# A change to a kernel

A Trainium2 kernel in Tile for eight cores. Each change is traced through the code before it is run; then its result is given, and at the end why.

## The inputs

From the reference program:

~~~python
kernel_name = 'mk_conv_seq_d1_conv_nhwc512_91566b'
~~~

The reference program's inputs, by name, type and shape, before any split over the cores:

~~~text
x: bfloat16 [8, 30, 30, 512]
L0_conv_w_q: bfloat16 [512, 512]
L0_conv_b_q: bfloat16 [512]
L0_conv_w_k: bfloat16 [512, 512]
L0_conv_b_k: bfloat16 [512]
L0_conv_w_v: bfloat16 [512, 512]
L0_conv_b_v: bfloat16 [512]
L0_conv_w_o: bfloat16 [512, 512]
L0_conv_b_o: bfloat16 [512]
L0_conv_dist_bias: bfloat16 [60, 8]
L0_conv_dir_bias: bfloat16 [16, 8]
L0_conv_ln1_g: bfloat16 [512]
L0_conv_ln1_b: bfloat16 [512]
L0_conv_w1: bfloat16 [512, 2048]
L0_conv_b1: bfloat16 [2048]
L0_conv_w2: bfloat16 [2048, 512]
L0_conv_b2: bfloat16 [512]
L0_conv_ln2_g: bfloat16 [512]
L0_conv_ln2_b: bfloat16 [512]
~~~

## The kernel

This version passes the check below. Lines that stand in the diff are not repeated here, as marked.

~~~python
import numpy as np
import ml_dtypes
# ... lines 3 to 8 stand in the diff
ALU = mybir.AluOpType
AX = mybir.AxisListType
G = 30
S = G * G
D = 512
NH = 8
DK = 64
FF = 2048
EPS = 1e-5
KT = 120
NKT = 8
SP = KT * NKT
BL = 450
OFF = (0, 128, 256, 322)
# ... lines 23 to 37 stand in the diff
    ri = (ang / (2.0 * np.pi) * 16.0).astype(np.int64) % 16
    ri = np.where((dh == 0) & (dw == 0), 0, ri)
    ok = (np.abs(dh) < G) & (np.abs(dw) < G)
    oh = np.zeros((76, TR, PITCH), np.float32)
    for i in range(TR):
        for j in range(PITCH):
            if ok[i, j]:
                oh[di[i, j], i, j] = 1.0
                oh[60 + ri[i, j], i, j] = 1.0
# ... lines 47 to 317 stand in the diff
~~~

## The check

Each version is built for the chip and then run in the instruction-level simulator with its race detector on. The run must end, and the outputs must be finite and agree with the reference within bounds. A version can fail by a data race, a semaphore race, a deadlock, NaN or inf, wrong values, a read of memory that it has not written, or a refusal by the build. The simulator fills memory that was never written with NaN and refuses most reads of bytes that still belong to an earlier tile. Tile gives a tile its slot at its first write; tiles of one tag take their slots in the order in which the code first writes them, while other ready work may be reordered; a deadlock over slots is found when the kernel is built.

## Change 1, to the kernel above

~~~diff
--- before.py
+++ after.py
@@ -3,6 +3,7 @@
 import concourse.bass as bass
 import concourse.tile as tile
 from concourse import mybir
+from concourse.replica_groups import get_cc_xor_peer_info
 BF = mybir.dt.bfloat16
 F32 = mybir.dt.float32
 AF = mybir.ActivationFunctionType
@@ -23,15 +24,18 @@
 PITCH = 60
 TR = 62
 TN = TR * PITCH
-MR = 43
-ML = MR * PITCH
+ML = 43 * PITCH
+MLQ = 58 * PITCH
+BIAS_MAX = 8.0
+INV_MIN, INV_MAX = 4e-31, 1.1e26
+GOOD = 2 * 128 * 64 + 2 * 76 * NH
 def input_shard_spec():
     return {"x": (("core_a", "core_b", "hbm"), None, None, None)}
-def _one_hot_bias_table():
+def _one_hot_bias_table(sign):
     a = np.arange(TR)[:, None]
     b = np.arange(PITCH)[None, :]
-    dh = a - 29 + 0 * b
-    dw = b - 29 + 0 * a
+    dh = sign * (a - 29) + 0 * b
+    dw = sign * (b - 29) + 0 * a
     dist = np.sqrt(dh.astype(np.float64) ** 2 + dw.astype(np.float64) ** 2)
     di = np.minimum(dist.astype(np.int64), 59)
     ang = np.arctan2(dh.astype(np.float64), dw.astype(np.float64)) + np.pi
@@ -47,271 +51,420 @@
     return oh.reshape(76, TN).astype(ml_dtypes.bfloat16)
 def kernel(tc, ins, outs):
     nc = tc.nc
-    x = ins["x"].rearrange("b h w d -> (b h w) d")
-    out = outs[0].rearrange("b h w d -> b (h w) d")
-    W = {k[len("L0_conv_"):]: v for k, v in ins.items() if k != "x"}
-    onehot_d = nc.inline_tensor(_one_hot_bias_table(), "bias_onehot")
-    ident_d = nc.inline_tensor(np.eye(128, dtype=np.float32).astype(ml_dtypes.bfloat16), "ident128")
-    tab_d = nc.dram_tensor("bias_exp_table", [NH, TN], BF)
-    land_d = nc.dram_tensor("landing", [8, 8, 128, D], BF)
-    def bcast(v, n):
-        h = v[:]
-        return bass.AP(h.tensor, h.offset, [[0, n], [1, D]])
-    def colvec(v, n):
-        return v[:].rearrange("(n p) -> p n", p=128)
     with (
         tc.sbuf_pool(name="const", bufs=1) as cp,
         tc.sbuf_pool(name="big", bufs=1) as bp,
         tc.sbuf_pool(name="lap", bufs=1) as lp,
-        tc.sbuf_pool(name="mbuf", bufs=2) as mp,
-        tc.sbuf_pool(name="pbuf", bufs=3) as pp,
+        tc.sbuf_pool(name="lap2", bufs=1) as l2,
         tc.sbuf_pool(name="work", bufs=2) as wp,
         tc.sbuf_pool(name="small", bufs=4) as sp,
         tc.psum_pool(name="psS", bufs=2) as psS,
         tc.psum_pool(name="psC", bufs=2) as psC,
         tc.psum_pool(name="psM", bufs=2) as psM,
+        tc.manual_schedule(engines={mybir.EngineType.PE, mybir.EngineType.SP}),
     ):
-        ident = cp.tile([128, 128], BF, name="ident")
-        nc.sync.dma_start(ident[:], ident_d[:])
-        xs = lp.tile([KT, NKT, D], BF, name="xs", offset=0)
-        for t in range(0, 6, 2):
-            nc.sync.dma_start(xs[:, t:t + 2, :], x[t * KT:(t + 2) * KT, :].rearrange("(t p) d -> p t d", p=KT))
-        nc.sync.dma_start(xs[:, 6, :], x[6 * KT:7 * KT, :])
-        nc.sync.dma_start(xs[0:60, 7, :], x[7 * KT:S, :])
-        wq = lp.tile([128, 4, D], BF, name="wq", offset=24576)
-        wk = lp.tile([128, 4, D], BF, name="wk", offset=28672)
-        wv = lp.tile([128, 4, D], BF, name="wv", offset=32768)
-        wo = bp.tile([128, 4, D], BF, name="wo")
-        for t_, n_ in ((wq, "w_q"), (wk, "w_k")):
-            nc.scalar.dma_start(t_[:], W[n_][:, :].rearrange("(k p) n -> p k n", p=128))
-        tabs = cp.tile([76, NH], BF, name="tabs")
-        nc.scalar.dma_start(tabs[0:60, :], W["dist_bias"][:, :])
-        nc.scalar.dma_start(tabs[60:76, :], W["dir_bias"][:, :])
-        oh = lp.tile([76, TN], BF, name="oh", offset=8192)
-        nc.scalar.dma_start(oh[:], onehot_d[:])
-        nc.scalar.dma_start(wv[:], W["w_v"][:, :].rearrange("(k p) n -> p k n", p=128))
-        def vec128(name, n):
-            raw = cp.tile([128, n], BF, name=name + "_r")
-            nc.gpsimd.dma_start(raw[:], colvec(W[name], n))
-            v = cp.tile([128, n], F32, name=name + "_c")
-            nc.gpsimd.tensor_copy(v[:], raw[:])
-            return v
-        def row128(name):
-            v = cp.tile([128, D], BF, name=name + "_b")
-            nc.gpsimd.dma_start(v[:], bcast(W[name], 128))
-            return v
-        bq = vec128("b_q", 4)
-        bk = vec128("b_k", 4)
-        bv = row128("b_v")
-        bqs = cp.tile([128, 4], F32, name="bqs")
-        nc.gpsimd.tensor_scalar_mul(bqs[:], bq[:], 0.125)
-        KE = bp.tile([128, NH, SP], BF, name="KE")
-        nc.gpsimd.memset(KE[:], 0.0)
-        VA = bp.tile([KT, NKT, NH, DK + 1], BF, name="VA")
-        nc.vector.memset(VA[:, 7, :, :], 0.0)
-        nc.vector.memset(VA[:, 0:7, :, DK:DK + 1], 1.0)
-        nc.vector.memset(VA[0:60, 7, :, DK:DK + 1], 1.0)
-        bo = row128("b_o")
-        g1 = vec128("ln1_g", 4)
-        b1l = vec128("ln1_b", 4)
-        bf1 = vec128("b1", 16)
-        g1r, b1r, b2r = row128("ln1_g"), row128("ln1_b"), row128("b2")
-        g2r, b2l = row128("ln2_g"), row128("ln2_b")
-        b12 = cp.tile([128, D], BF, name="b12")
-        nc.gpsimd.tensor_tensor(b12[:], b1r[:], b2r[:], ALU.add)
-        epsm = cp.tile([128, 1], F32, name="epsm")
-        nc.gpsimd.memset(epsm[:], -0.5)
-        ones = cp.tile([KT, KT], F32, name="ones")
-        nc.vector.memset(ones[:], -1.0 / KT)
-        xr = bp.tile([128, 8, D], BF, name="xr")
-        xT = lp.tile([128, 4, S], BF, name="xT", offset=36864)
+        _body(tc, nc, ins, outs, cp, bp, lp, l2, wp, sp, psS, psC, psM)
+def _body(tc, nc, ins, outs, cp, bp, lp, l2, wp, sp, psS, psC, psM):
+    x = ins["x"].rearrange("b h w d -> (b h w) d")
+    out = outs[0].rearrange("b h w d -> b (h w) d")
+    W = {k[len("L0_conv_"):]: v for k, v in ins.items() if k != "x"}
+    onehot_d = nc.inline_tensor(_one_hot_bias_table(1), "bias_onehot")
+    onehot_q_d = nc.inline_tensor(_one_hot_bias_table(-1), "bias_onehot_by_query")
+    ident_d = nc.inline_tensor(np.eye(128, dtype=np.float32).astype(ml_dtypes.bfloat16), "ident128")
+    tab_d = nc.dram_tensor("bias_exp_table", [NH, TN], BF)
+    tabq_d = nc.dram_tensor("bias_table_by_query", [NH, TN], F32)
+    ctx_d = nc.dram_tensor("ctx_rows", [S, D], BF)
+    ident = cp.tile([128, 128], BF, name="ident")
+    nc.scalar.dma_start(ident[:], ident_d[:])
+    xs = lp.tile([KT, NKT, D], BF, name="xs", offset=0)
+    for t in range(0, 6, 2):
+        nc.sync.dma_start(xs[:, t:t + 2, :], x[t * KT:(t + 2) * KT, :].rearrange("(t p) d -> p t d", p=KT))
+    nc.sync.dma_start(xs[:, 6, :], x[6 * KT:7 * KT, :])
+    nc.sync.dma_start(xs[0:60, 7, :], x[7 * KT:S, :])
+    def weight(pool, name, n, **kw):
+        w = pool.tile([128, W[name].shape[0] // 128, n], BF, name="t_" + name, **kw)
+        return w, W[name][:, :].rearrange("(k p) n -> p k n", p=128)
+    wq, wq_d = weight(lp, "w_q", D, offset=24576)
+    wk, wk_d = weight(lp, "w_k", D, offset=28672)
+    wv, wv_d = weight(lp, "w_v", D, offset=32768)
+    wo, wo_d = weight(bp, "w_o", D)
+    w1, w1_d = weight(bp, "w1", FF)
+    oh = lp.tile([76, TN], BF, name="oh", offset=8192)
+    nc.scalar.dma_start(wq[:], wq_d)
+    tabs = cp.tile([76, NH], BF, name="tabs")
+    nc.scalar.dma_start(tabs[0:60, :], W["dist_bias"][:, :])
+    nc.scalar.dma_start(tabs[60:76, :], W["dir_bias"][:, :])
+    nc.scalar.dma_start(wk[:], wk_d)
+    nc.sync.dma_start(oh[:], onehot_d[:])
+    nc.sync.dma_start(wv[:], wv_d)
+    def colvec(v):
+        return v[:].rearrange("(n p) -> p n", p=128)
+    def vec128(name, n, eng):
+        raw = cp.tile([128, n], BF, name=name + "_r")
+        eng.dma_start(raw[:], colvec(W[name]))
+        v = cp.tile([128, n], F32, name=name + "_c")
+        nc.gpsimd.tensor_copy(v[:], raw[:])
+        return v
+    def row128(name, eng):
+        v = cp.tile([128, D], BF, name=name + "_b")
+        h = W[name][:]
+        eng.dma_start(v[:], bass.AP(h.tensor, h.offset, [[0, 128], [1, D]]))
+        return v
+    bq = vec128("b_q", 4, nc.gpsimd)
+    bk = vec128("b_k", 4, nc.gpsimd)
+    bv = row128("b_v", nc.gpsimd)
+    bqs = cp.tile([128, 4], F32, name="bqs")
+    nc.gpsimd.tensor_scalar_mul(bqs[:], bq[:], 0.125)
+    KE = l2.tile([128, NH, SP], BF, name="KE", offset=0)
+    Q = l2.tile([128, 4, S], BF, name="Q", offset=15360)
+    VA = l2.tile([KT, NKT, NH, DK + 1], BF, name="VA", offset=22560)
+    for p in range(4):
+        nc.vector.memset(KE[64:128, 2 * p, :], 0.0)
+        nc.vector.memset(KE[0:64, 2 * p + 1, :], 0.0)
+        nc.vector.memset(KE[0:64, 2 * p, S:SP], 0.0)
+        nc.vector.memset(KE[64:128, 2 * p + 1, S:SP], 0.0)
+    nc.gpsimd.memset(VA[:, 7, :, :], 0.0)
+    nc.gpsimd.memset(VA[:, 0:7, :, DK:DK + 1], 1.0)
+    nc.gpsimd.memset(VA[0:60, 7, :, DK:DK + 1], 1.0)
+    powm = cp.tile([128, 1], F32, name="powm")
+    nc.gpsimd.memset(powm[:], -0.5)
+    ones = cp.tile([KT, KT], F32, name="ones")
+    nc.vector.memset(ones[:], -1.0 / KT)
+    xT = lp.tile([128, 4, S], BF, name="xT", offset=36864)
+    for t in range(NKT):
+        n = KT if t < 7 else 60
+        ps = psM.tile([128, 4, 128], BF, name="ps_t", tag="mm")
+        for k in range(4):
+            nc.tensor.transpose(ps[:, k, 0:n], xs[0:n, t, k * 128:(k + 1) * 128], ident[0:n, 0:n])
+        dst, src = xT[:, :, t * KT:t * KT + n], ps[:, :, 0:n]
+        if t % 2 == 0:
+            nc.vector.tensor_copy(dst, src)
+        else:
+            nc.scalar.activation(dst, src, AF.Copy)
+    nshift = cp.tile([KT, NH], F32, name="nshift")
+    def proj_q(p, b):
+        c = slice(b * BL, (b + 1) * BL)
+        ps = psM.tile([128, 512], F32, name="ps_q", tag="mm")
+        for k in range(4):
+            nc.tensor.matmul(ps[:, 0:BL], wq[:, k, p * 128:(p + 1) * 128], xT[:, k, c], start=(k == 0), stop=(k == 3))
+        if p == 0:
+            nc.scalar.activation(Q[:, p, c], ps[:, 0:BL], AF.Identity, bias=bqs[:, p:p + 1], scale=0.125)
+        else:
+            nc.vector.tensor_scalar(Q[:, p, c], ps[:, 0:BL], 0.125, bqs[:, p:p + 1], ALU.mult, ALU.add)
+    def proj_k(p, b):
+        c = slice(b * BL, (b + 1) * BL)
+        ps = psM.tile([128, 512], F32, name="ps_k", tag="mm")
+        for k in range(4):
+            nc.tensor.matmul(ps[:, 0:BL], wk[:, k, p * 128:(p + 1) * 128], xT[:, k, c], start=(k == 0), stop=(k == 3))
+        nc.vector.tensor_scalar_add(KE[0:64, 2 * p, c], ps[0:64, 0:BL], bk[0:64, p:p + 1])
+        if p == 0:
+            nc.scalar.activation(KE[64:128, 2 * p + 1, c], ps[64:128, 0:BL], AF.Identity, bias=bk[64:128, p:p + 1])
+        else:
+            nc.vector.tensor_scalar_add(KE[64:128, 2 * p + 1, c], ps[64:128, 0:BL], bk[64:128, p:p + 1])
+    top = {}
+    def shift_max(p):
+        top[p] = sp.tile([KT, 2], F32, name="cs", tag="cs")
+        ps = psM.tile([128, 2, 128], F32, name="ps_e", tag="mm")
+        for e in range(2):
+            nc.tensor.matmul(ps[0:KT, e, :], KE[:, 2 * p + e, KT:2 * KT], Q[:, p, 0:128], start=True, stop=True)
+        nc.vector.tensor_reduce(top[p][:], ps[0:KT, :, :], AX.X, ALU.max)
+    def shift_mean(p):
+        ps = psM.tile([128, 512], F32, name="ps_c", tag="mm")
+        nc.tensor.matmul(ps[0:KT, 0:2], ones[:], top[p][:], start=True, stop=True)
+        nc.vector.tensor_copy(nshift[:, 2 * p:2 * p + 2], ps[0:KT, 0:2])
+    def v_tile(t):
+        n = KT if t < 7 else 60
+        ps = psM.tile([128, 512], F32, name="ps_v", tag="mm")
+        for k in range(4):
+            nc.tensor.matmul(ps[0:n, :], xT[:, k, t * KT:t * KT + n], wv[:, k, :], start=(k == 0), stop=(k == 3))
+        nc.vector.tensor_tensor(VA[0:n, t, :, 0:DK], ps[0:n, :].rearrange("p (h d) -> p h d", h=NH),
+                                bv[0:n, :].rearrange("p (h d) -> p h d", h=NH), ALU.add)
+    te = lp.tile([NH, TN], BF, name="te", offset=16384)
+    def bias_table(c):
+        ps = psS.tile([128, 2, 512], F32, name="ps_b", tag="s")
+        for s in range(2):
+            o = (2 * c + s) * 465
+            nc.tensor.matmul(ps[0:NH, s, 0:465], tabs[:], oh[:, o:o + 465], start=True, stop=True)
+        nc.scalar.activation(te[:, 2 * c * 465:(2 * c + 2) * 465].rearrange("h (s n) -> h s n", s=2),
+                             ps[0:NH, :, 0:465], AF.Exp)
+    proj_q(0, 0)
+    proj_k(0, 0)
+    for c in range(4):
+        bias_table(c)
+    nc.sync.dma_start(tab_d[:], te[:])
+    shift_max(0)
+    proj_q(0, 1)
+    proj_k(0, 1)
+    shift_mean(0)
+    th = tab_d[:]
+    def bias_tile(h, b):
+        m = l2.tile([KT, ML], BF, name="M", tag="M", offset=30880, bufs=4)
+        first = 15 * PITCH * (1 - b)
+        nc.sync.dma_start(m[:], bass.AP(th.tensor, th.offset + h * TN + first, [[PITCH, 4], [1, G], [1, ML]]))
+        return m
+    RL = cp.tile([128, 16, 4], F32, name="RL")
+    def part(b, h, u, P, m):
+        ps = psS.tile([128, 2, 512], F32, name="ps_s", tag="s")
+        for s in range(2):
+            t = 2 * u + s
+            nc.tensor.matmul(ps[0:KT, s, 0:BL], KE[:, h, t * KT:(t + 1) * KT], Q[:, h // 2, b * BL:(b + 1) * BL],
+                             start=True, stop=True)
+        pv = P[:, 2 * u:2 * u + 2, :]
+        nc.scalar.activation(pv, ps[0:KT, :, 0:BL], AF.Exp, bias=nshift[:, h:h + 1])
+        o0 = (8 * u + 14) * PITCH + 29
+        mv = bass.AP(m.tensor, m.offset + o0, [list(m.ap[0]), [4 * PITCH, 2], [-PITCH, 15], [-1, G]])
+        p4 = pv.rearrange("p s (a c) -> p s a c", c=G)
+        nc.vector.tensor_tensor(p4, p4, mv, ALU.mult)
+    ctx = bp.tile([128, 8, D], BF, name="ctx")
+    pend = []
+    def drain_one():
+        C, b, h, P, i = pend.pop(0)
+        if C[0] is None:
+            C[0] = psC.tile([128, 4, DK + 1], F32, name="C", tag="c")
+        o = OFF[i]
+        c = C[0]
         for t in range(NKT):
-            n = KT if t < 7 else 60
-            ps = psM.tile([128, 4, 128], BF, name="ps_t", tag="mm")
+            nc.tensor.matmul(c[:, i, :], P[:, t, o:o + 128], VA[:, t, h, :], start=(t == 0), stop=(t == NKT - 1))
+        if i == 3:
+            r = RL[:, b * 8 + h, :]
+            nc.vector.reciprocal(r, c[:, :, DK])
+            rb = bass.AP(r.tensor, r.offset, [list(r.ap[0]), list(r.ap[1]), [0, DK]])
+            nc.vector.tensor_tensor(ctx[:, 4 * b:4 * b + 4, h * DK:(h + 1) * DK], c[:, :, 0:DK], rb, ALU.mult)
+    def layer_norm_stats(y):
+        st = sp.tile([128, 6], F32, name="st", tag="st")
+        nc.vector.bn_stats(st[:], y)
+        mv = sp.tile([128, 2], F32, name="mv", tag="mv")
+        nc.vector.bn_aggr(mv[:], st[:])
+        rs = sp.tile([128, 1], F32, name="rs", tag="rs")
+        nc.gpsimd.tensor_scalar_add(rs[:], mv[:, 1:2], EPS)
+        nc.gpsimd.tensor_tensor(rs[:], rs[:], powm[:], ALU.pow)
+        return mv, rs
+    z1 = bp.tile([128, 8, D], BF, name="z1")
+    res = bp.tile([128, 8, D], BF, name="res")
+    aT = bp.tile([128, 4, S], BF, name="aT")
+    xr = bp.tile([128, 8, D], BF, name="xr")
+    cTs = {}
+    def oproj_t(j, eng=None):
+        ps = psM.tile([128, 4, 128], BF, name="ps_ct", tag="mm")
+        for k in range(4):
+            nc.tensor.transpose(ps[:, k, :], ctx[:, j, k * 128:(k + 1) * 128], ident[:])
+        cTs[j] = wp.tile([128, 4, 128], BF, name="cT", tag="cT")
+        if eng is nc.vector:
+            nc.vector.tensor_copy(cTs[j][:], ps[:])
+        else:
+            nc.scalar.activation(cTs[j][:], ps[:], AF.Copy)
+    def oproj_m(j):
+        cT = cTs.pop(j)
+        ps = psM.tile([128, 512], F32, name="ps_o", tag="mm")
+        for k in range(4):
+            nc.tensor.matmul(ps[:], cT[:, k, :], wo[:, k, :], start=(k == 0), stop=(k == 3))
+        y = wp.tile([128, D], F32, name="y", tag="y")
+        nc.vector.tensor_tensor(y[:], ps[:], xr[:, j, :], ALU.add)
+        mv, rs = layer_norm_stats(y[:])
+        nc.vector.tensor_scalar(z1[:, j, :], y[:], mv[:, 0:1], rs[:], ALU.subtract, ALU.mult)
+    def residual(b):
+        for j in range(4 * b, 4 * b + 4):
+            nc.gpsimd.tensor_tensor(res[:, j, :], z1[:, j, :], vecs["g1r"][:], ALU.mult)
+            nc.gpsimd.tensor_tensor(res[:, j, :], res[:, j, :], vecs["b12"][:], ALU.add)
+    def to_features(b):
+        for k in range(4):
+            ps = psC.tile([128, 512], BF, name="ps_at", tag="c")
+            for i, o in enumerate(OFF):
+                nc.tensor.transpose(ps[:, o:o + 128], z1[:, 4 * b + i, k * 128:(k + 1) * 128], ident[:])
+            nc.vector.tensor_scalar(aT[:, k, b * BL:(b + 1) * BL], ps[:, 0:BL], vecs["g1"][:, k:k + 1],
+                                    vecs["b1l"][:, k:k + 1], ALU.mult, ALU.add)
+    def ffn1(b, hT, f):
+        ps = psS.tile([128, 2, 512], F32, name="ps_h", tag="s")
+        for e in range(2):
             for k in range(4):
-                nc.tensor.transpose(ps[:, k, 0:n], xs[0:n, t, k * 128:(k + 1) * 128], ident[0:n, 0:n])
-            dst, src = xT[:, :, t * KT:t * KT + n], ps[:, :, 0:n]
-            if t % 2 == 0:
-                nc.vector.tensor_copy(dst, src)
-            else:
-                nc.scalar.activation(dst, src, AF.Copy)
-        Q = bp.tile([128, 4, S], BF, name="Q")
-        def proj_qk(p):
-            ps = psS.tile([128, 2, 512], F32, name="ps_q", tag="s")
-            for b in range(2):
-                for k in range(4):
-                    nc.tensor.matmul(ps[:, b, 0:BL], wq[:, k, p * 128:(p + 1) * 128], xT[:, k, b * BL:(b + 1) * BL],
-                                     start=(k == 0), stop=(k == 3))
-            nc.scalar.activation(Q[:, p, :].rearrange("q (b n) -> q b n", b=2), ps[:, :, 0:BL], AF.Identity,
-                                 bias=bqs[:, p:p + 1], scale=0.125)
-            ps = psS.tile([128, 2, 512], F32, name="ps_k", tag="s")
-            for b in range(2):
-                for k in range(4):
-                    nc.tensor.matmul(ps[:, b, 0:BL], wk[:, k, p * 128:(p + 1) * 128], xT[:, k, b * BL:(b + 1) * BL],
-                                     start=(k == 0), stop=(k == 3))
-            nc.vector.tensor_scalar_add(KE[0:64, 2 * p, 0:S].rearrange("q (b n) -> q b n", b=2), ps[0:64, :, 0:BL], bk[0:64, p:p + 1])
-            nc.scalar.activation(KE[64:128, 2 * p + 1, 0:S].rearrange("q (b n) -> q b n", b=2), ps[64:128, :, 0:BL], AF.Identity,
-                                 bias=bk[64:128, p:p + 1])
-        def bias_table():
-            te = lp.tile([NH, TN], BF, name="te", offset=16384)
-            for c in range(4):
-                ps = psS.tile([128, 2, 512], F32, name="ps_b", tag="s")
+                nc.tensor.matmul(ps[:, e, 0:BL], w1[:, k, (f + e) * 128:(f + e + 1) * 128], aT[:, k, b * BL:(b + 1) * BL],
+                                 start=(k == 0), stop=(k == 3))
+            nc.scalar.activation(hT[:, f + e, :], ps[:, e, 0:BL], AF.Gelu, bias=vecs["bf1"][:, f + e:f + e + 1])
+    def ffn2(hT, j):
+        o = OFF[j % 4]
+        ps = psM.tile([128, 512], F32, name="ps_f", tag="mm")
+        for f in range(16):
+            nc.tensor.matmul(ps[:], hT[:, f, o:o + 128], w2[:, f, :], start=(f == 0), stop=(f == 15))
+        y = wp.tile([128, D], F32, name="y2", tag="y")
+        nc.vector.tensor_tensor(y[:], ps[:], res[:, j, :], ALU.add)
+        mv, rs = layer_norm_stats(y[:])
+        z = wp.tile([128, D], BF, name="z2", tag="z2")
+        nc.vector.tensor_scalar(z[:], y[:], mv[:, 0:1], rs[:], ALU.subtract, ALU.mult)
+        nc.vector.tensor_tensor(z[:], z[:], vecs["g2r"][:], ALU.mult)
+        fin = wp.tile([128, D], BF, name="fin", tag="fin", bufs=4)
+        nc.vector.tensor_tensor(fin[:], z[:], vecs["b2l"][:], ALU.add)
+        return fin
+    vecs = {}
+    def load_vecs():
+        for k_, n in (("bo", "b_o"), ("g1r", "ln1_g"), ("b1r", "ln1_b"), ("b2", "b2"), ("g2r", "ln2_g"), ("b2l", "ln2_b")):
+            vecs[k_] = row128(n, nc.sync)
+        vecs["g1"] = vec128("ln1_g", 4, nc.sync)
+        vecs["b1l"] = vec128("ln1_b", 4, nc.sync)
+        vecs["bf1"] = vec128("b1", 16, nc.sync)
+        vecs["b12"] = cp.tile([128, D], BF, name="b12")
+        nc.gpsimd.tensor_tensor(vecs["b12"][:], vecs["b1r"][:], vecs["b2"][:], ALU.add)
+    def load_xr(b):
+        for i, o in enumerate(OFF):
+            j = 4 * b + i
+            nc.sync.dma_start(xr[:, j, :], x[b * BL + o:b * BL + o + 128, :])
+            nc.gpsimd.tensor_tensor(xr[:, j, :], xr[:, j, :], vecs["bo"][:], ALU.add)
+    units = [(0, 0), (1, 0), (0, 1), (1, 1)] + [(h, 0) for h in range(2, 8)] + [(h, 1) for h in range(2, 8)]
+    fill = {}
+    def at(n, f, *a):
+        fill.setdefault(n, []).append((f, a))
+    for t in range(8):
+        at(t // 2, v_tile, t)
+    for p, ns in ((1, (4, 6, 8, 10, 12, 13)), (2, (14, 16, 18, 20, 22, 23)), (3, (24, 26, 28, 30, 32, 33))):
+        for n, (f, a) in zip(ns, ((proj_q, (p, 0)), (proj_k, (p, 0)), (proj_q, (p, 1)), (proj_k, (p, 1)),
+                                  (shift_max, (p,)), (shift_mean, (p,)))):
+            at(n, f, *a)
+    for i in range(4):
+        at(46 + 3 * i, oproj_t, i)
+        at(47 + 3 * i, oproj_m, i)
+    w2 = None
+    Ms = {}
+    for n in range(4):
+        Ms[n] = bias_tile(*units[n])
+    load_vecs()
+    nc.sync.dma_start(wo[:], wo_d)
+    nc.sync.dma_start(w1[:], w1_d)
+    for n, (h, b) in enumerate(units):
+        if n not in Ms:
+            Ms[n] = bias_tile(h, b)
+        if n == 6:
+            load_xr(0)
+        if n == 10:
+            w2, w2_d = weight(lp, "w2", D, offset=24576)
+            nc.sync.dma_start(w2[:], w2_d)
+            load_xr(1)
+        P = l2.tile([KT, NKT, BL], BF, name="P", tag="P", offset=51776, bufs=3)
+        C = [None]
+        for u in range(4):
+            part(b, h, u, P, Ms[n][:])
+            if pend:
+                drain_one()
+            for f, a in fill.pop(4 * n + u, ()):
+                f(*a)
+        pend.extend((C, b, h, P, i) for i in range(4))
+    to_features(0)
+    while pend:
+        drain_one()
+    good = cp.tile([128, 4], F32, name="good")
+    nc.gpsimd.memset(good[:], 0.0)
+    junk = cp.tile([128, 64], BF, name="junk")
+    one1 = cp.tile([128, 1], F32, name="one1")
+    nc.gpsimd.memset(one1[:], 1.0)
+    for c, (v, lim, op) in enumerate(((tabs[:], -BIAS_MAX, ALU.is_ge), (tabs[:], BIAS_MAX, ALU.is_le),
+                                      (RL[:].rearrange("p a b -> p (a b)"), INV_MIN, ALU.is_ge),
+                                      (RL[:].rearrange("p a b -> p (a b)"), INV_MAX, ALU.is_le))):
+        np_, nf = v.shape
+        nc.vector.tensor_scalar(junk[0:np_, 0:nf], v, lim, None, op, ALU.add, accum_out=good[0:np_, c:c + 1])
+    def exact_attention():
+        ohq = lp.tile([76, TN], BF, name="ohq", offset=14432)
+        nc.sync.dma_start(ohq[:], onehot_q_d[:])
+        tq = l2.tile([NH, TN], F32, name="tq", offset=51776)
+        for c in range(4):
+            ps = psS.tile([128, 2, 512], F32, name="ps_bq", tag="s")
+            for s in range(2):
+                o = (2 * c + s) * 465
+                nc.tensor.matmul(ps[0:NH, s, 0:465], tabs[:], ohq[:, o:o + 465], start=True, stop=True)
+            nc.vector.tensor_copy(tq[:, 2 * c * 465:(2 * c + 2) * 465].rearrange("h (s n) -> h s n", s=2),
+                                  ps[0:NH, :, 0:465])
+        nc.sync.dma_start(tabq_d[:], tq[:])
+        tqh = tabq_d[:]
+        mq = l2.tile([KT, MLQ], F32, name="mq", offset=30880)
+        sc = l2.tile([KT, S], F32, name="sc", offset=44800)
+        pr = l2.tile([KT, S], BF, name="pr", offset=48416)
+        pT = l2.tile([KT, NKT, KT], BF, name="pT", offset=66688)
+        cf = l2.tile([KT, NKT, DK], BF, name="cf", offset=68640)
+        for h in range(NH):
+            nc.sync.dma_start(mq[:], bass.AP(tqh.tensor, tqh.offset + h * TN, [[PITCH, 4], [1, G], [1, MLQ]]))
+            for t in range(NKT):
+                n = KT if t < 7 else 60
+                q = slice(t * KT, t * KT + n)
+                ps = psS.tile([128, 2, 512], F32, name="ps_x", tag="s")
                 for s in range(2):
-                    o = (2 * c + s) * 465
-                    nc.tensor.matmul(ps[0:NH, s, 0:465], tabs[:], oh[:, o:o + 465], start=True, stop=True)
-                nc.scalar.activation(te[:, 2 * c * 465:(2 * c + 2) * 465].rearrange("h (s n) -> h s n", s=2),
-                                     ps[0:NH, :, 0:465], AF.Exp)
-            nc.sync.dma_start(tab_d[:], te[:])
-        bias_table()
-        th = tab_d[:]
-        def bias_tile(b, p):
-            m = mp.tile([KT, 2, ML], BF, name="M", tag="M")
-            for e in range(2):
-                src = bass.AP(th.tensor, th.offset + (2 * p + e) * TN + (15 - 15 * b) * PITCH,
-                              [[PITCH, 4], [1, G], [1, ML]])
-                nc.sync.dma_start(m[:, e, :], src)
-            return m
-        for p in range(4):
-            proj_qk(p)
+                    nc.tensor.matmul(ps[0:n, s, 0:BL], Q[:, h // 2, q], KE[:, h, s * BL:(s + 1) * BL], start=True, stop=True)
+                m = mq[0:n, :]
+                for s in range(2):
+                    o0 = (29 + 4 * t - 15 * s) * PITCH + 29
+                    mv = bass.AP(m.tensor, m.offset + o0, [list(m.ap[0]), [-PITCH, 15], [-1, G]])
+                    nc.vector.tensor_tensor(sc[0:n, s * BL:(s + 1) * BL].rearrange("p (a c) -> p a c", c=G),
+                                            ps[0:n, s, 0:BL].rearrange("p (a c) -> p a c", c=G), mv, ALU.add)
+                nm = sp.tile([KT, 1], F32, name="nm", tag="nm")
+                nc.vector.tensor_reduce(nm[0:n], sc[0:n, :], AX.X, ALU.max, negate=True)
+                nc.scalar.activation(pr[0:n, :], sc[0:n, :], AF.Exp, bias=nm[0:n])
+                pt = psM.tile([128, NKT, 128], BF, name="ps_p", tag="mm")
+                for c in range(NKT):
+                    w = KT if c < 7 else 60
+                    nc.tensor.transpose(pt[0:w, c, 0:n], pr[0:n, c * KT:c * KT + w], ident[0:n, 0:n])
+                nc.vector.tensor_copy(pT[:, 0:7, 0:n], pt[0:KT, 0:7, 0:n])
+                nc.vector.tensor_copy(pT[0:60, 7, 0:n], pt[0:60, 7, 0:n])
+                av = psC.tile([128, DK + 1], F32, name="ps_av", tag="c")
+                for c in range(NKT):
+                    w = KT if c < 7 else 60
+                    nc.tensor.matmul(av[0:n, :], pT[0:w, c, 0:n], VA[0:w, c, h, :], start=(c == 0), stop=(c == NKT - 1))
+                rl = sp.tile([KT, 1], F32, name="rlx", tag="rlx")
+                nc.vector.reciprocal(rl[0:n], av[0:n, DK:DK + 1])
+                nc.vector.tensor_scalar(cf[0:n, t, :], av[0:n, 0:DK], rl[0:n], None, ALU.mult)
+            hc = slice(h * DK, (h + 1) * DK)
+            nc.sync.dma_start(ctx_d[0:7 * KT, hc].rearrange("(t p) d -> p t d", p=KT), cf[:, 0:7, :])
+            nc.sync.dma_start(ctx_d[7 * KT:S, hc], cf[0:60, 7, :])
         for b in range(2):
             for i, o in enumerate(OFF):
-                nc.gpsimd.dma_start(xr[:, 4 * b + i, :], x[b * BL + o:b * BL + o + 128, :])
-        nc.scalar.dma_start(wo[:], W["w_o"][:, :].rearrange("(k p) n -> p k n", p=128))
-        w1 = bp.tile([128, 4, FF], BF, name="w1")
-        nc.scalar.dma_start(w1[:], W["w1"][:, :].rearrange("(k p) n -> p k n", p=128))
-        for j in range(8):
-            nc.gpsimd.tensor_tensor(xr[:, j, :], xr[:, j, :], bo[:], ALU.add)
-        cs = cp.tile([KT, NH], F32, name="cs")
-        for hh in range(0, NH, 4):
-            ps = psS.tile([128, 2, 512], F32, name="ps_e", tag="s")
-            pv = ps[:].rearrange("p a (c n) -> p (a c) n", n=128)
-            for h in range(hh, hh + 4):
-                nc.tensor.matmul(pv[0:KT, h - hh, :], KE[:, h, 3 * KT:4 * KT], Q[:, h // 2, 0:128], start=True, stop=True)
-            nc.vector.tensor_reduce(cs[:, hh:hh + 4], pv[0:KT, 0:4, :], AX.X, ALU.max)
-        ps = psM.tile([128, 512], F32, name="ps_c", tag="mm")
-        nc.tensor.matmul(ps[0:KT, 0:NH], ones[:], cs[:], start=True, stop=True)
-        nshift = cp.tile([KT, NH], F32, name="nshift")
-        nc.vector.tensor_copy(nshift[:], ps[0:KT, 0:NH])
-        for t in range(NKT):
-            n = KT if t < 7 else 60
-            ps = psM.tile([128, 512], F32, name="ps_v", tag="mm")
-            for k in range(4):
-                nc.tensor.matmul(ps[0:n, :], xT[:, k, t * KT:t * KT + n], wv[:, k, :], start=(k == 0), stop=(k == 3))
-            nc.vector.tensor_tensor(VA[0:n, t, :, 0:DK], ps[0:n, :].rearrange("p (h d) -> p h d", h=NH),
-                                    bv[0:n, :].rearrange("p (h d) -> p h d", h=NH), ALU.add)
-        w2 = lp.tile([128, 16, D], BF, name="w2", offset=24576)
-        nc.sync.dma_start(w2[:], W["w2"][:, :].rearrange("(k p) n -> p k n", p=128))
-        mt = [None]
-        RL = cp.tile([128, 16, 4], F32, name="RL")
-        def scores(b, h):
-            P = pp.tile([KT, NKT, BL], BF, name="P", tag="P")
-            if h % 2 == 0:
-                mt[0] = bias_tile(b, h // 2)
-            m = mt[0][:, h % 2, :]
-            for u in range(4):
-                ps = psS.tile([128, 2, 512], F32, name="ps_s", tag="s")
-                for s in range(2):
-                    t = 2 * u + s
-                    nc.tensor.matmul(ps[0:KT, s, 0:BL], KE[:, h, t * KT:(t + 1) * KT], Q[:, h // 2, b * BL:(b + 1) * BL],
-                                     start=True, stop=True)
-                pv = P[:, 2 * u:2 * u + 2, :]
-                nc.scalar.activation(pv, ps[0:KT, :, 0:BL], AF.Exp, bias=nshift[:, h:h + 1])
-                o0 = (4 * 2 * u + 14) * PITCH + 29
-                mv = bass.AP(m.tensor, m.offset + o0, [list(m.ap[0]), [4 * PITCH, 2], [-PITCH, 15], [-1, G]])
-                p4 = pv.rearrange("p s (a c) -> p s a c", c=G)
-                nc.vector.tensor_tensor(p4, p4, mv, ALU.mult)
-            return P
-        def av(b, h, P, ctx):
-            C = psC.tile([128, 4, DK + 1], F32, name="C", tag="c")
-            for i, o in enumerate(OFF):
-                for q in range(NKT):
-                    t = q
-                    nc.tensor.matmul(C[:, i, :], P[:, q, o:o + 128], VA[:, t, h, :], start=(q == 0), stop=(q == NKT - 1))
-            r = RL[:, b * 8 + h, :]
-            nc.vector.reciprocal(r, C[:, :, DK])
-            rb = bass.AP(r.tensor, r.offset, [list(r.ap[0]), list(r.ap[1]), [0, DK]])
-            nc.vector.tensor_tensor(ctx[:, :, h * DK:(h + 1) * DK], C[:, :, 0:DK], rb, ALU.mult)
-        def layer_norm_stats(y):
-            st = sp.tile([128, 6], F32, name="st", tag="st")
-            nc.vector.bn_stats(st[:], y)
-            mv = sp.tile([128, 2], F32, name="mv", tag="mv")
-            nc.vector.bn_aggr(mv[:], st[:])
-            rs = sp.tile([128, 1], F32, name="rs", tag="rs")
-            nc.gpsimd.tensor_scalar_add(rs[:], mv[:, 1:2], EPS)
-            nc.gpsimd.tensor_tensor(rs[:], rs[:], epsm[:], ALU.pow)
-            return mv, rs
-        def oproj(b, ctx, aT, res):
-            cT = wp.tile([128, 4, 4, 128], BF, name="cT", tag="cT", bufs=1)
-            for i in range(4):
-                ps = psM.tile([128, 4, 128], BF, name="ps_ct", tag="mm")
-                for k in range(4):
-                    nc.tensor.transpose(ps[:, k, :], ctx[:, i, k * 128:(k + 1) * 128], ident[:])
-                nc.vector.tensor_copy(cT[:, :, i, :], ps[:])
-            z = wp.tile([128, 4, D], BF, name="z", tag="z", bufs=1)
-            for i in range(4):
-                ps = psM.tile([128, 512], F32, name="ps_o", tag="mm")
-                for k in range(4):
-                    nc.tensor.matmul(ps[:], cT[:, k, i, :], wo[:, k, :], start=(k == 0), stop=(k == 3))
-                y = wp.tile([128, D], F32, name="y", tag="y")
-                nc.vector.tensor_tensor(y[:], ps[:], xr[:, 4 * b + i, :], ALU.add)
-                mv, rs = layer_norm_stats(y[:])
-                nc.vector.tensor_scalar(z[:, i, :], y[:], mv[:, 0:1], rs[:], ALU.subtract, ALU.mult)
-                nc.gpsimd.tensor_tensor(res[:, i, :], z[:, i, :], g1r[:], ALU.mult)
-                nc.gpsimd.tensor_tensor(res[:, i, :], res[:, i, :], b12[:], ALU.add)
-            for k in range(4):
-                ps = psM.tile([128, 512], BF, name="ps_at", tag="mm")
-                for i, o in enumerate(OFF):
-                    nc.tensor.transpose(ps[:, o:o + 128], z[:, i, k * 128:(k + 1) * 128], ident[:])
-                nc.vector.tensor_scalar(aT[:, k, :], ps[:, 0:BL], g1[:, k:k + 1], b1l[:, k:k + 1], ALU.mult, ALU.add)
-        def ffn1(aT, hT, fs):
-            for f in fs:
-                ps = psM.tile([128, 512], F32, name="ps_h", tag="mm")
-                for k in range(4):
-                    nc.tensor.matmul(ps[:, 0:BL], w1[:, k, f * 128:(f + 1) * 128], aT[:, k, :], start=(k == 0), stop=(k == 3))
-                nc.scalar.activation(hT[:, f, :], ps[:, 0:BL], AF.Gelu, bias=bf1[:, f:f + 1])
-        def ffn2(hT, res, i):
-            o = OFF[i]
-            ps = psM.tile([128, 512], F32, name="ps_f", tag="mm")
-            for f in range(16):
-                nc.tensor.matmul(ps[:], hT[:, f, o:o + 128], w2[:, f, :], start=(f == 0), stop=(f == 15))
-            y = wp.tile([128, D], F32, name="y2", tag="y")
-            nc.vector.tensor_tensor(y[:], ps[:], res[:, i, :], ALU.add)
-            mv, rs = layer_norm_stats(y[:])
-            z = wp.tile([128, D], BF, name="z2", tag="z2")
-            nc.vector.tensor_scalar(z[:], y[:], mv[:, 0:1], rs[:], ALU.subtract, ALU.mult)
-            nc.vector.tensor_tensor(z[:], z[:], g2r[:], ALU.mult)
-            fin = wp.tile([128, D], BF, name="fin", tag="fin", bufs=3)
-            nc.vector.tensor_tensor(fin[:], z[:], b2l[:], ALU.add)
-            return fin
-        with tc.collective(replica_groups=[list(range(8))], shared_outs=[land_d[:]], sems=8) as cc:
-            def send(b, i, fin):
-                j = 4 * b + i
-                dst = land_d[j].rearrange("r p d -> p r d")
-                inc = cc.remote_dma_broadcast_einops(dst, fin[:], remote_sem=cc.sems[j], repeat="R p d -> S p R d")
-                cc.wait_inc(cc.sems[j], inc, acquire=[dst])
-                lo = 0 if i < 3 else 62
-                r0 = b * BL + OFF[i]
-                nc.sync.dma_start(out[:, r0 + lo:r0 + 128, :], land_d[j, :, lo:128, :])
-            ctxs = [bp.tile([128, 4, D], BF, name="ctx%d" % b) for b in range(2)]
-            aTs = [bp.tile([128, 4, BL], BF, name="aT%d" % b) for b in range(2)]
-            ress = [bp.tile([128, 4, D], BF, name="res%d" % b) for b in range(2)]
-            hT = lp.tile([128, 16, BL], BF, name="hT", offset=0)
-            prev = None
-            for b in range(2):
-                for h in range(NH):
-                    P = scores(b, h)
-                    if prev is not None:
-                        av(*prev)
-                        if prev[0] == 0 and prev[1] == NH - 1:
-                            oproj(0, ctxs[0], aTs[0], ress[0])
-                        if prev[0] == 1 and prev[1] % 2 == 0:
-                            ffn1(aTs[0], hT, range(prev[1] * 2, prev[1] * 2 + 4))
-                    prev = (b, h, P, ctxs[b])
-            av(*prev)
-            for i in range(4):
-                send(0, i, ffn2(hT, ress[0], i))
-            oproj(1, ctxs[1], aTs[1], ress[1])
-            hT2 = lp.tile([128, 16, BL], BF, name="hT2", offset=0)
-            ffn1(aTs[1], hT2, range(16))
-            for i in range(4):
-                send(1, i, ffn2(hT2, ress[1], i))
+                nc.sync.dma_start(ctx[:, 4 * b + i, :], ctx_d[b * BL + o:b * BL + o + 128, :])
+    h0 = lp.tile([128, 16, BL], BF, name="hT0", offset=0)
+    ffn1(0, h0, 0)
+    ps = psM.tile([128, 512], F32, name="ps_g", tag="mm")
+    nc.tensor.matmul(ps[0:1, 0:4], one1[:], good[:], start=True, stop=True)
+    cnt = cp.tile([1, 1], F32, name="cnt")
+    nc.vector.tensor_reduce(cnt[:], ps[0:1, 0:4], AX.X, ALU.add)
+    cnti = cp.tile([1, 1], mybir.dt.int32, name="cnti")
+    nc.vector.tensor_copy(cnti[:], cnt[:])
+    ffn1(0, h0, 2)
+    ET = mybir.EngineType
+    safe = nc.values_load(cnti[0:1, 0:1], engines=[ET.PE, ET.Activation, ET.DVE, ET.SP, ET.Pool])
+    ffn1(0, h0, 4)
+    with tc.If(safe < GOOD, preferred_fallthrough_block=False):
+        exact_attention()
+        for j in range(4):
+            oproj_t(j)
+            oproj_m(j)
+        to_features(0)
+        for f in (0, 2, 4):
+            ffn1(0, h0, f)
+    land = l2.tile([128, 8, 7, D], BF, name="land", offset=0)
+    h1 = l2.tile([128, 16, BL], BF, name="hT1", offset=57344)
+    with tc.collective(replica_groups=[list(range(8))], shared_outs=[land[:]], sems=8) as cc:
+        def send(j, fin):
+            lo = 62 if j % 4 == 3 else 0
+            r0 = (j // 4) * BL + OFF[j % 4]
+            nc.scalar.dma_start(out[0, r0 + lo:r0 + 128, :], fin[lo:128, :])
+            total = sum(bin(get_cc_xor_peer_info(r, r).peer_dma_mask).count("1") for r in range(1, 8))
+            for arm in tc.SwitchCoreId([ET.Pool, ET.SP], n=128):
+                rank = arm.logical % 8
+                if rank:
+                    to = get_cc_xor_peer_info(arm.logical, rank, node_id_4=arm.node_id_4)
+                    cc.remote_dma(land[lo:128, j, rank - 1, :], fin[lo:128, :], remote_sem=cc.sems[j], pid=to.peer_pid,
+                                  routing_id=to.peer_routing_id, dma_engine_mask=to.peer_dma_mask)
+                else:
+                    cc.wait_entry_barrier(synchronizes=[land[:]])
+                    cc.wait_inc(cc.sems[j], total, acquire=[land[:, j, :, :]])
+                    nc.sync.dma_start(out[1:8, r0 + lo:r0 + 128, :].rearrange("r p d -> p r d"), land[lo:128, j, :, :])
+        oproj_t(4)
+        for j in range(4, 8):
+            ffn1(0, h0, 6 + 2 * (j - 4))
+            oproj_m(j)
+            if j < 7:
+                oproj_t(j + 1)
+        residual(0)
+        ffn1(0, h0, 14)
+        send(0, ffn2(h0, 0))
+        to_features(1)
+        residual(1)
+        for i in range(1, 4):
+            send(i, ffn2(h0, i))
+        for f in range(0, 16, 2):
+            ffn1(1, h1, f)
+        for i in range(4):
+            send(4 + i, ffn2(h1, 4 + i))
~~~

### Trace

1. The diff, hunk by hunk.
 - Import: `get_cc_xor_peer_info`.
 - Constants: `ML` keeps 2580, `MLQ` = 3480; `GOOD` and the range limits are new. The one-hot table gains a sign.
 - Pools: `mbuf` and `pbuf` go, `lap2` comes with explicit offsets. PE and SP become manually scheduled.
 - Front: projections are split by pair and half. `KE`, `Q`, `VA` move into `l2`. `nshift` is filled two columns at a time.
 - Main loop: 16 units of 4 steps, with a `fill` table keyed by `4 * n + u`.
 - Guard: `good`, `cnti`, `values_load`, and `tc.If` around `exact_attention`.
 - Collective: `land` in SBUF, sent to rank 0 with `remote_dma`, one of 8 semaphores per `j`.

2. Offsets in `lp`, bytes per partition.
 - `xs` 0–8192, `oh` 8192–15632, `te` 16384–23824, `wq`/`wk`/`wv` 24576–36864, `xT` 36864–44064.
 - `w2` at 24576–40960 overlays the weights and `xT`. Its DMA is written at `n == 10`; the last `xT` user is `proj_k(3, 1)` at step 30, unit 7. The order is right.
 - `hT0` is 0–14400 and `ohq` starts at 14432, so they do not overlap.

3. Offsets in `l2`.
 - `KE` 0–15360, `Q` to 22560, `VA` to 30880. Four `M` slots of 5160 (5184 padded) end at 51616, below 51776. Three `P` slots of 7200 end at 73376.
 - In the fallback `mq` is 30880–44800, `sc` to 48400, `pr` 48416–50216, `tq` 51776–66656, `pT` 66688–68608, `cf` 68640–69664. None overlaps another.
 - `land` is 8·7·512·2 = 57344 and `h1` starts there.
 - Totals: `lp` 44064, `l2` 73376, `big` 60448, `work` 12288, `const` near 10 KB. That is about 200 KB, more than 5 KiB under the 208 KiB left usable.

4. PSUM. `psS` takes 2 × 2 banks, `psC` 2, `psM` 2: eight. `ps_e` holds two closed single-matmul groups in disjoint columns of one bank. `ps_p`, [128, 8, 128] bf16, is 2048 bytes, one bank.

5. Bias windows.
 - `bias_tile` reads at most 900 + 180 + 29 + 2579 = 3688, below 3720. In `part`, u = 3 gives 38·60 + 29 + 240 = 2549, below 2580; the minimum is 0.
 - By query, t = 7, s = 0 starts at 57·60 + 29 = 3449, below 3480; t = 0, s = 1 goes down to 0. Row 29 + qr − kr with sign −1 gives dh = kr − qr, the same as the key form. Both windows hold.

6. Which step writes each column of `nshift` before `part` reads it? The reader is `nc.scalar.activation(pv, ps[0:KT, :, 0:BL], AF.Exp, bias=nshift[:, h:h + 1])`. The only writer is `shift_mean(p)`, columns `2 * p:2 * p + 2`.
 - p = 0: `shift_mean(0)` stands before the loop. Units 0 to 3 use heads 0 and 1. Covered.
 - p = 1: mean at step 13. Head 2 is unit 4, steps 16–19. Covered.
 - p = 2: mean at step 23. Head 4 is unit 6, steps 24–27. Covered, with one step to spare.
 - p = 3: the tuple is `(24, 26, 28, 30, 32, 33)`, so `shift_max` is at 32 and `shift_mean` at 33. `units` is four entries, then heads 2 to 7 with b = 0: unit 4 is head 2, unit 8 is head 6. Unit 8 covers steps 32–35.

7. Order inside a step: `part(...)`, then `drain_one()`, then `fill.pop(4 * n + u, ())`. At step 32 `part(0, 6, 0, ...)` reads `nshift[:, 6:7]`, and only afterwards does `shift_max(3)` run. At step 33 `part(0, 6, 1, ...)` reads the column again, and then `shift_mean(3)` writes columns 6 and 7. So two activations precede the first write in the code.

8. Could another line have filled those bytes, or could scheduling save the read? `nshift = cp.tile([KT, NH], F32, name="nshift")` gets no memset, and the earlier writes cover columns 0–5 only. Dependencies are recorded in the order of tracing, so the later write becomes a write after the read; reordering cannot put it first. PE is in manual order as well, and `shift_mean(3)`'s matmul is traced after both score matmuls. Column 6 is therefore read unwritten, on every core and every schedule. Bytes never written hold NaN, so the bias of 120 partitions is NaN in steps 32 and 33.

9. Does the guard hide this? If the read went through with that NaN, `P` tiles 0–3 of unit 8 would become NaN, and so would `C` and `RL[:, 6, :]`. The comparisons would then count short of `GOOD` = 16384 + 1216 = 17600, and `exact_attention` would rewrite `ctx` and z1 rows 0–3. The final output might thus become finite, but only after the unwritten read, and the check fails such a read by itself.

10. Remaining places, briefly.
 - `ffn1` covers f = 0, 2, 4 before the `If` and 6 to 14 after it: all 16 columns of `h0`.
 - `oproj_t(0)` at step 46 follows the last b = 0 drain at step 43. `xr` rows 0–3 load at n = 6, before step 47.
 - `C` is created lazily, so `to_features(0)` takes its `psC` tiles before the last unit's `C`.
 - In the collective, each nonzero rank sends to its XOR peer with itself, core 0, into slot `rank - 1`. One semaphore per `j` is waited at the full total. Only rank 0 fills `out[1:8]`; whether other cores' outputs are compared is not printed.
 - The Trainium skill does not say how `remote_dma` waits on the entry barrier. That stays open but comes later.

11. Weighing. The first fault met is certain on every schedule: unit 8's first activation reads `nshift[:, 6:7]`, which `shift_mean(3)` writes only a step later. Its cause is an unwritten read. The forecast is a failure by a read of memory never written, with NaN on the way as the nearest alternative.

Verdict before the run: it reads memory that it has not written, or goes out of bounds (chance of passing: 7 in 100).

### Result

The version read memory that it had not written, or went out of bounds.

~~~text
concourse.bass_interp.WorkerFailure: Worker process crashed during simulation: 1 (exit code 1), 2 (exit code 1), 3 (exit code 1), 4 (exit code 1), 5 (exit code 1), 6 (exit code 1), 7 (exit code 1), 8 (exit code 1)
Worker 1 raised RuntimeError: Attempt to read data for sbuf tensor nshift_231 (id: 27) accessed memory that's uninitialized
(The other workers' errors are in this exception's `raised`, and on stderr.)
~~~

## Trying a fix

Steps 6 to 8 found this fault: `nshift_231` is the `nshift` tile, whose columns 6 and 7 `shift_mean(3)` fills at step 33, though unit 8 reads column 6 from step 32. The fill must be traced by step 31; pairs 1 and 2 already are early enough.

~~~diff
--- before.py
+++ after.py
@@ -315,5 +315,5 @@
     for t in range(8):
         at(t // 2, v_tile, t)
-    for p, ns in ((1, (4, 6, 8, 10, 12, 13)), (2, (14, 16, 18, 20, 22, 23)), (3, (24, 26, 28, 30, 32, 33))):
+    for p, ns in ((1, (4, 6, 8, 10, 12, 13)), (2, (14, 16, 18, 20, 22, 23)), (3, (24, 26, 28, 29, 30, 31))):
         for n, (f, a) in zip(ns, ((proj_q, (p, 0)), (proj_k, (p, 0)), (proj_q, (p, 1)), (proj_k, (p, 1)),
                                   (shift_max, (p,)), (shift_mean, (p,)))):
~~~

Pair 3 is projected by step 29, its maxima are taken at 30 and `nshift` columns 6 and 7 are written at 31, before unit 8 starts at 32. `shift_max(3)` needs only the first halves, written at 24 and 26. No tile or count is added, and two `psM` slots still suffice. The remaining risk is what the crash hid: the overlaid `land` and `h1`, the `tc.If`, and the order of remote writes behind the entry barrier. Chance of passing: 72 in 100.

The patched version passed the check.

The run confirms that filling `nshift` columns 6 and 7 at step 31 cures the fault, and that nothing behind the crash fails the check; the patched version was not run on a chip. Only three fills of pair 3 move earlier (30 to 29, 32 to 30 and 33 to 31), so the interleaving stays. The code shows no second place to mend. The pass does not show which side of `tc.If` ran.

## Why change 1 failed

The deciding rule is the check's: a version can fail by a read of memory that it has not written, as it does here by an activation's read of its bias. Before the change, `nc.vector.tensor_copy(nshift[:], ps[0:KT, 0:NH])` filled all eight columns ahead of every call of `scores`, so no order of the heads could reach an empty column.

A chip could be harmed too (not run): key tiles 0–3 would be scaled by stale bytes and tiles 4–7 by the real shift, so unless the two agreed the shift would not cancel in the softmax. By the code, stale values that leave `RL` between `INV_MIN` and `INV_MAX` would pass the `good` test.

The trace in hindsight. Steps 6 and 7 hold and decided the verdict. Three details slip: step 6 gives pair 2 "one step to spare", though its fill at step 23 has none, since at step 24 it would run after the first read of column 4; the `part` calls of steps 32 and 33 issue four score matmuls, where step 8 says "both", and the `z1` rows of step 9 are rewritten by `oproj_m` in the same `tc.If`, not by `exact_attention`. Recounted, two activations precede the write, as stated, and `GOOD` is 16384 + 1216 = 17600. The result shows that the guard of step 9 does not hide the read from the check; the finite output considered there stays not run. The failing run leaves the entry barrier doubt of step 10 open; the patched version passed with that code unchanged, which settles nothing about the chip. That step's remark on which cores' outputs are compared rests on lines not printed.

To carry over. When work is interleaved into a loop through a table of step numbers, compute for each produced column its fill step and its consumer's first step, and check whether the fill runs before or after the consumer inside one step.
